# A change to a kernel

A Trainium2 kernel in raw Bass. Each change is traced through the code before it is run; then its result is given, and at the end why.

## The inputs

From the reference program:

~~~python
kernel_name = 'mk_conv_seq_d2_conv_nchw1024_r2_ce673d'
~~~

The reference program's inputs, by name, type and shape:

~~~text
x: float32 [32, 512, 14, 14]
L0_conv_w1: float32 [128, 512, 1, 1]
L0_conv_b1: float32 [128]
L0_conv_g1: float32 [128]
L0_conv_be1: float32 [128]
L0_conv_w2: float32 [128, 128, 3, 3]
L0_conv_b2: float32 [128]
L0_conv_g2: float32 [128]
L0_conv_be2: float32 [128]
L0_conv_w3: float32 [512, 128, 1, 1]
L0_conv_b3: float32 [512]
L0_conv_g3: float32 [512]
L0_conv_be3: float32 [512]
L0_conv_residual_scale: float32 [1]
L1_conv_w1: float32 [128, 512, 1, 1]
L1_conv_w2: float32 [128, 128, 3, 3]
L1_conv_w3: float32 [512, 128, 1, 1]
L1_conv_bias1b: float32 [1]
L1_conv_bias2a: float32 [1]
L1_conv_bias2b: float32 [1]
L1_conv_bias3a: float32 [1]
L1_conv_bias3b: float32 [1]
L1_conv_rscale: float32 [1]
L1_conv_rbias: float32 [1]
~~~

## The kernel

This version passes the check below. Parts that the changes do not touch are left out, as marked.

~~~python
from contextlib import ExitStack
import concourse.bass as bass
from concourse import mybir
F32 = mybir.dt.float32
F32R = mybir.dt.float32r
BF16 = mybir.dt.bfloat16
ALU = mybir.AluOpType
ACT = mybir.ActivationFunctionType
AXIS = mybir.AxisListType
P = 128
IMAGES, CHANNELS, H, W = 32, 512, 14, 14
CT = CHANNELS // P
# ... lines 13 to 17 left out
N = HALF * RW
NQ = 2 * N
TAPS = 9
U3 = 12
WT = CT + TAPS + CT
BANK = 512
BANKS = 8
EPS = 1e-5
TINY = 1e-30
COUNT = float(IMAGES * H * W)
XQ = 4
XS = 4
AT = 4
LAG = 3
CHUNKS = Q * NQ // P
BATCHES = -(-CHUNKS // 4)
B1, G1, BE1, B2, G2, BE2, B3, G3, BE3, NPAR = 0, 1, 2, 3, 4, 5, 6, 10, 14, 18
RES_SCALE, RSCALE, RBIAS, BIAS1B, BIAS2A, BIAS2B, BIAS3A, BIAS3B, NSC = 0, 1, 2, 3, 4, 5, 6, 7, 8
def build(nc, x_in, w0_in, w1_in, w3t_in, par_in, scal_in, out):
    with ExitStack() as ctx:
# ... lines 38 to 43 left out
        XB = 4 * CT * N
        x_at = region(U * XB)
        y_at = region(4 * Q * NQ)
        work_at = region(56896)
# ... lines 48 to 52 left out
        assert at <= nc.sbuf_usable_end, (at, nc.sbuf_usable_end)
        def place(name, shape, dtype, offset):
            return nc.alloc_sbuf_tensor_at(name, shape, dtype, offset=offset)
        x = place("x", [P, U, CT, N], F32, x_at)
        y = place("y", [P, Q, NQ], F32, y_at)
        xs0 = [(place(f"xh0_{s}", [P, CT, N], F32R, work_at + 2 * s * XB),
                place(f"xl0_{s}", [P, CT, N], F32R, work_at + (2 * s + 1) * XB)) for s in range(XS)]
        raw = place("raw", [P, CT + TAPS, P], F32, work_at + 2 * XS * XB)
        VB = 4 * 4 * N
        VK = ("vf", "vh")
        v0f, v0l, v0h = ([place(f"{n}0_{b}", [P, 4, N], d, work_at + (2 * b + k) * VB) for b in range(2)]
                         for n, d, k in (("vf", F32, 0), ("vl", F32R, 0), ("vh", F32R, 1)))
        PB = 4 * 2 * (HALF + 1) * RW
        a1p = [place(f"a1p_{b}", [P, 2, (HALF + 1) * RW], F32, work_at + 4 * VB + b * PB) for b in range(2)]
        raw1_at = work_at + 4 * VB + 2 * PB
        raw1 = place("raw1", [P, WT, P], F32, raw1_at)
        us1 = place("us1", [P, 2, 3 * P], F32, raw1_at + 4 * WT * P)
        raw3_at = raw1_at + 4 * (WT + 6) * P
        raw3 = place("raw3", [P, CT, P], F32, raw3_at)
        ident = place("ident", [P, P], F32, raw3_at + 4 * CT * P)
        squares = place("squares", [P, NQ], F32, raw3_at + 4 * (CT + 3) * P)
# ... lines 74 to 80 stand in the diff
        a0l = place("a0l", [P, 2, (HALF + 1) * RW], F32R, work_at + 4 * VB)
        assert (AT * 4 + 4) * 8 * P + 4 * NQ <= 4 * XB
        xh = place("xh", [P, CT, NQ], F32R, work_at)
        xl = place("xl", [P, CT, NQ], F32R, work_at + 2 * XB)
        t1p = a1p[0]
        v_at = work_at + 4 * XB + PB
        v_places = (v_at, y_at)
        vf, vl, vh = ([place(f"{n}1_{b}", [P, 4, N], d, v_places[b] + k * VB) for b in range(2)]
                      for n, d, k in (("vf", F32, 0), ("vl", F32R, 0), ("vh", F32R, 1)))
        t2_at = v_at + 2 * VB
        t2f = place("t2f", [P, NQ], F32, t2_at)
        t2h = place("t2h", [P, NQ], F32R, t2_at + 4 * NQ)
# ... lines 93 to 99 stand in the diff
        wu0, wu1 = halves("wu0", U3, wu_at), halves("wu1", U3, wu_at)
        wc, wd = halves("wc", CT, wc_at), halves("wd", CT, wd_at)
        us0 = place("us0", [P, 2, 3 * P], F32, wu_at + 4 * (U3 + 6) * P)
        def small(name, *shape, dtype=F32):
            nonlocal small_at
            n = 1
            for d in shape:
                n *= d
            t = place(name, [P, *shape], dtype, small_at)
            small_at += 32 * -(-4 * n // 32)
            return t
        par, scal = small("par", NPAR), small("scal", NSC)
        stats, tail_stats = small("stats", U - 1, 6), small("tail_stats", 9)
        sum2s, square2s = small("sum2s", U), small("square2s", Q + 1)
        total2, mean2, rest2 = small("total2", 2), small("mean2", 1), small("rest2", 2)
        mv = small("mv", 2)
        eps = small("eps", 1)
        scale1, shift1, scale2, shift2 = (small(n, 1) for n in ("scale1", "shift1", "scale2", "shift2"))
        scale3, shift3 = small("scale3", CT), small("shift3", CT)
        g3s, be3s = small("g3s", CT), small("be3s", CT)
        one, minus_mean = small("one", 1), small("minus_mean", 1)
        var_eps, std, r0, vrr, gr, mean_off = (small(n, CT) for n in ("var_eps", "std", "r0", "vrr", "gr", "mean_off"))
        minus_off = small("minus_off", CT)
        mean3, square3, moment3 = small("mean3", CT), small("square3", CT), small("moment3", CT)
        asum, amean = small("asum", Q + 1), small("amean", 1)
        half_g = small("half_g", 2 + CT)
        sp = small("sp", 8)
        bias_t1, bias_t2, bias_y = small("bias_t1", 1), small("bias_t2", 1), small("bias_y", 1)
        warm = place("warm", [P, N], BF16, small_at)
        small_at += 2 * N
        assert small_at <= at
        ps = ctx.enter_context(nc.psum_tensor("ps", [P, BANKS, BANK], F32))
        def sem(name):
            return ctx.enter_context(nc.semaphore(name))
        par_loaded, w0_loaded, w0u_loaded, w03_loaded, w1_loaded, w3t_loaded = (
            sem(n) for n in ("par_loaded", "w0_loaded", "w0u_loaded", "w03_loaded", "w1_loaded", "w3t_loaded"))
        x_tiles_loaded = [[sem(f"x{u}_loaded{c}") for c in range(CT)] for u in range(XQ)]
        x_loaded = [sem(f"x_loaded{i}") for i in range(XQ)]
        out_stored = sem("out_stored")
        one_ready, half_ready, warm_ready, ident_ready, pad_ready = (
            sem(n) for n in ("one_ready", "half_ready", "warm_ready", "ident_ready", "pad_ready"))
        dve_done, pool_done = sem("dve_done"), sem("pool_done")
        w1h_ready, w1l_ready, us0_ready, u0h_ready, u0l_ready, u0m_ready = (
            sem(n) for n in ("w1h_ready", "w1l_ready", "us0_ready", "u0h_ready", "u0l_ready", "u0m_ready"))
        wch_ready, wcl_ready, wdh_ready, wah_ready, wb_ready = (
            sem(n) for n in ("wch_ready", "wcl_ready", "wdh_ready", "wah_ready", "wb_ready"))
        xth_ready, xtl_ready = (
            sem(n) for n in ("xth_ready", "xtl_ready"))
        xh0_ready, xl0_ready, conv1_done, y1_ready, stats_done = (
            sem(n) for n in ("xh0_ready", "xl0_ready", "conv1_done", "y1_ready", "stats_done"))
        var_ready, std_ready, bn_ready, mean_ready = (sem(n) for n in ("var_ready", "std_ready", "bn_ready", "mean_ready"))
        rows_ready, first_ready, firsth_ready, firstl_ready = (
            sem(n) for n in ("rows_ready", "first_ready", "firsth_ready", "firstl_ready"))
        a1_ready, v0_ready, v0h_ready, v0l_ready, conv2_done = (
            sem(n) for n in ("a1_ready", "v0_ready", "v0h_ready", "v0l_ready", "conv2_done"))
        y2a_ready, y2b_ready, y2e_ready, y2_ready, square_ready = (
            sem(n) for n in ("y2a_ready", "y2b_ready", "y2e_ready", "y2_ready", "square_ready"))
        scale_ready, shift_ready, a0_ready, mean3_ready = (sem(n) for n in ("scale_ready", "shift_ready", "a0_ready", "mean3_ready"))
# ... lines 158 to 165 stand in the diff
            sem(n) for n in ("xh_ready", "xl_ready", "b_done", "t1_ready", "v_ready"))
        vh_ready, vl_ready, m_done, ta_ready, tb_ready = (
            sem(n) for n in ("vh_ready", "vl_ready", "m_done", "ta_ready", "tb_ready"))
        t2_ready, t2h_ready, t2l_ready, d_done, sum_ready, y_ready = (
            sem(n) for n in ("t2_ready", "t2h_ready", "t2l_ready", "d_done", "sum_ready", "y_ready"))
        unit_ready, unith_ready, unitl_ready = (sem(n) for n in ("unit_ready", "unith_ready", "unitl_ready"))
        block = ctx.enter_context(nc.Block())
        def y_unit(u):
            return y[:, u // 2, (u % 2) * N:(u % 2 + 1) * N]
# ... lines 175 to 184 left out
        def into_padded(buf):
            start = flat(buf[:, :, :])
            step = (HALF + 1) * RW + RW
            return bass.AP(tensor=start.tensor, offset=start.offset, ap=[list(start.ap[0]), [step, 2], [1, N]])
# ... lines 189 to 197 left out
        def quads_of(batch):
            return min((4 * batch + 4) * P - 1, CHUNKS * P - 1) // NQ + 1
        def chunks(batch):
            return range(4 * batch, min(4 * batch + 4, CHUNKS))
        SY, SZ, SX, SW = 0, 2, 4, 6
        def slot_m(q, k):
            return (SY if q % 2 else SX) + k if k < 2 else SW + k - 2
        def slot_a(q, c):
            if q < 2:
                return (SY, SZ, SX, SW)[c]
            if q == 2:
                return (SZ, SW)[c % 2]
            return SY if q % 2 else SX
        def slot_b(q):
# ... lines 212 to 217 stand in the diff
            return (a2h, a2l) if q in (Q - 3, Q - 1) else (t2h, t2l)
        @block.sync
        def _(sync):
            def load_x(u):
                sync.dma_start(x[:, u, :, :], x_in[:, u, :, :]).then_inc(x_loaded[u % XQ], 16)
            sync.dma_start(raw[:, 0:CT], w0_in[:, 0:CT]).then_inc(w0_loaded, 16)
            for c in (0, 2):
                sync.dma_start(x[:, 0, c, :], x_in[:, 0, c, :]).then_inc(x_tiles_loaded[0][c], 16)
            for u in range(1, XQ):
# ... lines 227 to 232 left out
                else:
                    sync.wait_ge(*landed(u - XQ))
                load_x(u)
            sync.dma_start(raw[:, CT:CT + TAPS], w0_in[:, CT:CT + TAPS]).then_inc(w0u_loaded, 16)
            sync.dma_start(par[:, :], par_in).then_inc(par_loaded, 16)
            sync.dma_start(scal[:, :], scal_in.rearrange("(a n) -> a n", a=1).to_broadcast([P, NSC])).then_inc(par_loaded, 16)
            sync.wait_ge(xl0_ready, whole_units(U - 2))
            sync.wait_ge(conv1_done, U)
            sync.dma_start(raw3[:, :, :], w0_in[:, CT + TAPS:WT]).then_inc(w03_loaded, 16)
            sync.dma_start(raw1[:, :, :], w1_in).then_inc(w1_loaded, 16)
            sync.wait_ge(conv2_done, 4 * Q)
            sync.dma_start(w3t[:, :, :], w3t_in).then_inc(w3t_loaded, 16)
            for q in range(Q - 3):
                sync.wait_ge(y_ready, 2 * q + 2)
                sync.dma_start(out[:, 2 * q:2 * q + 2, :, :], x[:, 2 * q:2 * q + 2, :, :]).then_inc(out_stored, 16)
            for u in (U - 6, U - 5):
                sync.wait_ge(y_ready, u + 1)
                sync.dma_start(out[:, u, :, :], x[:, u, :, :]).then_inc(out_stored, 16)
            for c in range(CT):
                sync.wait_ge(y_ready, U - 4 + c + 1)
                sync.dma_start(out[:, U - 4:U - 2, c, :], x_quad(Q - 2, c)).then_inc(out_stored, 16)
            finished = U - 4 + CT
            for u, tiles in ((U - 1, (0, 2)), (U - 1, (2, 4)), (U - 2, (0, 2)), (U - 2, (2, 3)), (U - 2, (3, 4))):
# ... lines 256 to 260 left out
        def _(pool):
            steps = [0]
            def chain(instruction):
                steps[0] += 1
                instruction.then_inc(pool_done, 1)
                pool.wait_ge(pool_done, steps[0])
            def split_low(low, full, high):
                return nc.gpsimd.tensor_tensor(low, full, high.bitcast(F32), ALU.subtract)
            pool.wait_ge(w0u_loaded, 16)
            g0, g1, g2 = (flat(raw[:, CT + 3 * i:CT + 3 * i + 3, :]) for i in range(3))
            chain(nc.gpsimd.tensor_tensor(us0[:, 0], g0, g2, ALU.add))
            chain(nc.gpsimd.tensor_tensor(us0[:, 1], us0[:, 0], g1, ALU.subtract))
# ... lines 273 to 281 left out
            chain(nc.gpsimd.memset(ident[:, :], 1.0))
# ... lines 283 to 288 left out
            split_low(wc[1][:, :, :], raw3[:, :, :], wc[0][:, :, :]).then_inc(wcl_ready, 1)
            pool.wait_ge(a2_act, 2)
            chain(nc.gpsimd.tensor_copy(a0h[:, :, :], pair(y[:, 0, :])))
            split_low(into_padded(a0l), pair(y[:, 0, :]), a0h[:, :, :]).then_inc(a0_ready, 1)
# ... lines 293 to 295 left out
            chain(nc.gpsimd.tensor_tensor(us1[:, 0], g0, g2, ALU.add))
            chain(nc.gpsimd.tensor_tensor(us1[:, 1], us1[:, 0], g1, ALU.subtract))
            chain(nc.gpsimd.tensor_tensor(us1[:, 0], us1[:, 0], g1, ALU.add))
# ... lines 299 to 302 left out
            chain(nc.gpsimd.tensor_copy(wu1[0][:, 6:12, :].rearrange("p b n -> p (b n)"), flat(us1[:, :, :])))
            def low_a2(q):
                pool.wait_ge(a2h_ready, q)
                high, low = halves_a(q)
                split_low(low[:, :], y[:, q, :], high[:, :]).then_inc(a2l_ready, 1)
            def high_a2(q):
                pool.wait_ge(a_done, CT * (q - 1))
# ... lines 310 to 313 left out
            pool.wait_ge(scale_ready, 1)
            nc.gpsimd.tensor_tensor(ul_outer, outer, uh_outer.bitcast(F32), ALU.subtract)
            pool.wait_ge(wcl_ready, 1)
# ... lines 317 to 319 left out
            nc.gpsimd.tensor_tensor(wu1[1][:, 6:12, :].rearrange("p b n -> p (b n)"), flat(us1[:, :, :]),
                                    wu1[0][:, 6:12, :].rearrange("p b n -> p (b n)").bitcast(F32), ALU.subtract).then_inc(wb_ready, 1)
# ... lines 322 to 328 left out
        def _(act):
# ... lines 330 to 334 left out
            nc.scalar.activation(wa0[0][:, :, :], raw[:, 0:CT], ACT.Copy).then_inc(w1h_ready, 1)
            def split_high(u):
# ... lines 337 to 340 left out
                if u in TILED:
                    for c in range(1, CT):
                        if u < XQ:
                            act.wait_ge(*tile_landed(u, c))
                        nc.scalar.activation(xs0[u % XS][0][:, c, :], x[:, u, c, :], ACT.Copy).then_inc(xth_ready, 1)
                else:
                    nc.scalar.activation(xs0[u % XS][0][:, 1:CT, :], x[:, u, 1:CT, :], ACT.Copy).then_inc(xh0_ready, 1)
            def evacuate1(u):
                act.wait_ge(conv1_done, u + 1)
                nc.scalar.activation(y_unit(u), ps[:, u % XS, 0:N], ACT.Copy).then_inc(y1_ready, 1)
# ... lines 351 to 357 left out
            nc.scalar.activation(wu0[0][:, 0:6, :].rearrange("p (a b) n -> p a b n", a=2),
                                 raw[:, CT:CT + TAPS, :].rearrange("p (a b) n -> p a b n", a=3)[:, 0:3:2], ACT.Copy).then_inc(u0h_ready, 1)
            evacuate1(U - 2)
            act.wait_ge(us0_ready, 1)
            nc.scalar.activation(flat(wu0[0][:, 6:12, :]), flat(us0[:, :, :]), ACT.Copy).then_inc(u0h_ready, 1)
            def square_root(n, w=1):
                act.wait_ge(var_ready, n)
# ... lines 365 to 367 left out
                nc.scalar.activation(std[:, 0:w], var_eps[:, 0:w], ACT.Sqrt).then_inc(std_ready, 1)
# ... lines 369 to 372 left out
            def normalise1(q):
# ... lines 374 to 377 left out
                nc.scalar.activation(into_padded(a1p[q % 2]), pair(y[:, q, :]), ACT.Relu,
                                     bias=shift1[:, 0:1], scale=scale1[:, 0:1]).then_inc(a1_ready, 1)
            def v0_high(q, k):
                act.wait_ge(v0_ready, 2 * (q - 1) + k + 1)
                part = slice(2 * k, 2 * k + 2)
                nc.scalar.activation(v0h[q % 2][:, part, :], v0f[q % 2][:, part, :], ACT.Copy).then_inc(v0h_ready, 1)
            def evacuate2(q):
                bank = 4 * (q % 2)
                if q == Q - 1:
                    act.wait_ge(conv2_done, 4 * q + 1)
                    nc.scalar.activation(y[:, q, N:NQ], ps[:, bank + 2, 0:N], ACT.Copy, scale=0.5)
                    nc.scalar.activation(y[:, q, 0:N], ps[:, bank + 2, 0:N], ACT.Copy, scale=0.5).then_inc(y2a_ready, 1)
                    return
                act.wait_ge(conv2_done, 4 * q + 2)
                nc.scalar.activation(y[:, q, N:NQ], ps[:, bank, 0:N], ACT.Copy, scale=-1.0)
                nc.scalar.activation(y[:, q, 0:N], ps[:, bank + 1, 0:N], ACT.Copy).then_inc(y2a_ready, 1)
            def square2(q):
# ... lines 395 to 397 left out
                nc.scalar.activation(squares[:, :], y[:, q, :], ACT.Square, accum_out=square2s[:, q:q + 1]).then_inc(square_ready, 1)
            def square2_last(i, k):
# ... lines 400 to 402 left out
                nc.scalar.activation(squares[:, part], y[:, Q - 1, part], ACT.Square, accum_out=square2s[:, Q - 1 + i:Q + i]).then_inc(square_ready, 1)
# ... lines 404 to 406 left out
            def first_high(k):
                act.wait_ge(first_ready, k + 1)
                nc.scalar.activation(v0h[0][:, k, :], v0f[0][:, k, :], ACT.Copy).then_inc(firsth_ready, 1)
# ... lines 410 to 414 left out
            for q in range(Q):
# ... lines 416 to 431 left out
                if q == 4:
                    act.wait_ge(w03_loaded, 16)
                    nc.scalar.activation(wc[0][:, :, :], raw3[:, :, :], ACT.Copy).then_inc(wch_ready, 1)
                if q == 5:
                    act.wait_ge(w1_loaded, 16)
                    nc.scalar.activation(wd[0][:, :, :], raw1[:, CT + TAPS:WT, :], ACT.Copy).then_inc(wdh_ready, 1)
                if q == 6:
                    nc.scalar.activation(wa1[0][:, :, :], raw1[:, 0:CT, :], ACT.Copy).then_inc(wah_ready, 1)
# ... lines 440 to 445 left out
            def normalise2_first():
                for k, part in enumerate((slice(0, FIRST), slice(FIRST, NQ))):
                    nc.scalar.activation(y[:, 0, part], y[:, 0, part], ACT.Relu, bias=shift2[:, 0:1], scale=scale2[:, 0:1],
                                         accum_out=asum[:, k * Q:k * Q + 1]).then_inc(a2_act, 1)
            def normalise2(q):
                nc.scalar.activation(y[:, q, :], y[:, q, :], ACT.Relu, bias=shift2[:, 0:1], scale=scale2[:, 0:1],
                                     accum_out=asum[:, q:q + 1]).then_inc(a2_act, 1)
            def turned_high(i):
                act.wait_ge(turned, i + 1)
                if i >= AT:
                    act.wait_ge(moments_done, i - AT + 1)
                k = len(chunks(i))
                nc.scalar.activation(at3[i % AT][:, 0:k, 0:P], ps[:, i % 4, 0:k * P].rearrange("p (k n) -> p k n", k=k), ACT.Copy).then_inc(th_ready, 1)
# ... lines 459 to 467 left out
                    normalise2(ACT_RELU[4])
            def high_a2(q):
                if q in POOL_RELU:
                    act.wait_ge(a2_dve, POOL_RELU.index(q) + 1)
                else:
                    act.wait_ge(a2_act, ACT_RELU.index(q) + 2)
                if q > 1:
                    act.wait_ge(a_done, CT * q)
                nc.scalar.activation(halves_a(q)[0][:, :], y[:, q, :], ACT.Copy).then_inc(a2h_ready, 1)
# ... lines 477 to 485 stand in the diff
            for c in range(CT):
                nc.scalar.activation(shift3[:, c:c + 1], minus_off[:, c:c + 1], ACT.Identity,
                                     bias=be3s[:, c:c + 1], scale=scale3[:, c:c + 1]).then_inc(shift_ready, 1)
            def relu1(q, c):
                if q == 0:
                    act.wait_ge(shift_ready, c + 1)
                act.wait_ge(s_ready, CT * q + c + 1)
                nc.scalar.activation(x_quad(q, c), x_quad(q, c), ACT.Relu, bias=shift3[:, c:c + 1]).then_inc(x1_ready, 1)
            def high_x(q, k):
# ... lines 495 to 498 left out
                nc.scalar.activation(xh[:, part, :].rearrange("p c (u n) -> p c u n", u=2),
                                     x[:, 2 * q:2 * q + 2, part, :].rearrange("p u c n -> p c u n"), ACT.Copy).then_inc(xh_ready, 1)
            def fill_t1(q):
# ... lines 502 to 504 left out
                nc.scalar.activation(into_padded(t1p), ps[:, slot_b(q):slot_b(q) + 2, 0:N], ACT.Identity, bias=bias_t1[:, 0:1]).then_inc(t1_ready, 1)
            def high_v(q, k):
                act.wait_ge(v_ready, 2 * q + k + 1)
                part = slice(2 * k, 2 * k + 2)
                nc.scalar.activation(vh[q % 2][:, part, :], vf[q % 2][:, part, :], ACT.Copy).then_inc(vh_ready, 1)
            def evacuate_m(q):
# ... lines 511 to 513 left out
                nc.scalar.activation(t2f[:, N:NQ], ps[:, slot_m(q, 0), 0:N], ACT.Copy, scale=-1.0)
                nc.scalar.activation(t2f[:, 0:N], ps[:, slot_m(q, 1), 0:N], ACT.Copy).then_inc(ta_ready, 1)
            def high_t2(q):
                act.wait_ge(t2_ready, q + 1)
                if q == 0:
                    act.wait_ge(a_done, CT * 3)
                elif q == Q - 3:
                    act.wait_ge(a_done, CT * Q)
# ... lines 522 to 531 left out
            def evacuate_last():
                act.wait_ge(m_done, 4 * (Q - 1) + 1)
                act.wait_ge(t2l_ready, Q - 1)
                for k in range(2):
                    last = nc.scalar.activation(t2f[:, k * N:k * N + N], ps[:, SW, 0:N], ACT.Identity, scale=0.5, bias=bias_t2[:, 0:1])
                last.then_inc(ta_ready, 1)
            def high_unit(i, k):
# ... lines 539 to 542 left out
                nc.scalar.activation(halves_t2(Q - 1)[0][:, part], t2f[:, part], ACT.Copy).then_inc(unith_ready, 1)
# ... lines 544 to 611 left out
        def _(dve):
            steps = [0]
            def chain(instruction):
                steps[0] += 1
                instruction.then_inc(dve_done, 1)
                dve.wait_ge(dve_done, steps[0])
            nc.vector.memset(warm[:, :], 0.0).then_inc(warm_ready, 1)
            nc.vector.memset(one[:, :], 1.0).then_inc(one_ready, 1)
            nc.vector.memset(eps[:, :], EPS)
            nc.vector.memset(tail_stats[:, 0:1], float((U - 1) * N))
            dve.wait_ge(w1h_ready, 1)
            nc.vector.tensor_tensor(wa0[1][:, :, :], raw[:, 0:CT], wa0[0][:, :, :].bitcast(F32), ALU.subtract).then_inc(w1l_ready, 1)
            def split_low(u):
                if u in TILED:
                    for c in range(1, CT):
                        dve.wait_ge(xth_ready, 3 * TILED.index(u) + c)
                        nc.vector.tensor_tensor(xs0[u % XS][1][:, c, :], x[:, u, c, :], xs0[u % XS][0][:, c, :].bitcast(F32),
                                                ALU.subtract).then_inc(xtl_ready, 1)
                else:
                    dve.wait_ge(xh0_ready, whole_units(u))
                    nc.vector.tensor_tensor(xs0[u % XS][1][:, 1:CT, :], x[:, u, 1:CT, :], xs0[u % XS][0][:, 1:CT, :].bitcast(F32),
                                            ALU.subtract).then_inc(xl0_ready, 1)
# ... lines 634 to 647 left out
            nc.vector.tensor_tensor(u0l_outer, raw[:, CT:CT + TAPS, :].rearrange("p (a b) n -> p a (b n)", a=3)[:, 0:3:2],
                                    u0h_outer.bitcast(F32), ALU.subtract).then_inc(u0l_ready, 1)
            gather1(U - 2)
            dve.wait_ge(stats_done, U - 1)
            chain(nc.vector.bn_aggr(tail_stats[:, 1:3], stats[:, :, :].rearrange("p g s -> p (g s)")))
# ... lines 653 to 655 left out
            def scale_shift1(n, half_gamma, beta, scale, shift):
                nc.vector.tensor_scalar(minus_mean[:, :], mean_off[:, 0:1], -1.0, None, ALU.mult)
                dve.wait_ge(var_ready, n)
                chain(nc.vector.reciprocal(r0[:, 0:1], var_eps[:, 0:1]))
                dve.wait_ge(std_ready, n)
                nc.vector.scalar_tensor_tensor(gr[:, 0:1], r0[:, 0:1], std[:, 0:1], half_gamma, ALU.mult, ALU.mult)
                chain(nc.vector.scalar_tensor_tensor(vrr[:, 0:1], r0[:, 0:1], std[:, 0:1], std[:, 0:1], ALU.mult, ALU.mult))
                chain(nc.vector.scalar_tensor_tensor(scale, vrr[:, 0:1], -3.0, gr[:, 0:1], ALU.add, ALU.mult))
                nc.vector.scalar_tensor_tensor(shift, scale, minus_mean[:, 0:1], beta, ALU.mult, ALU.add).then_inc(bn_ready, 1)
                dve.wait_ge(bn_ready, n)
            def batch_norm(n, bias, half_gamma, beta, scale, shift):
                nc.vector.bn_aggr(mv[:, :], tail_stats[:, :]).then_inc(var_ready, 1)
                dve.wait_ge(var_ready, n)
                nc.vector.tensor_scalar(var_eps[:, 0:1], mv[:, 1:2], EPS, None, ALU.add)
                chain(nc.vector.scalar_tensor_tensor(mean_off[:, 0:1], mv[:, 0:1], bias, bias, ALU.add, ALU.subtract))
                scale_shift1(n, half_gamma, beta, scale, shift)
            def col(c, w=1):
                return par[:, c:c + w]
            dve.wait_ge(half_ready, 2)
            dve.wait_ge(stats_done, U)
            batch_norm(1, col(B1), half_g[:, 0:1], col(BE1), scale1[:, :], shift1[:, :])
            def transform(sums, rows, k, done):
                if k == 0:
                    nc.vector.tensor_tensor(sums[:, 0:2, :], padded(rows)[:, :, 0:N], padded(rows)[:, :, RW:RW + N], ALU.subtract).then_inc(done, 1)
                else:
                    even, odd = even_odd(rows)
                    nc.vector.tensor_tensor(sums[:, 2, :], even, odd, ALU.add)
                    nc.vector.tensor_tensor(sums[:, 3, :], odd, even, ALU.subtract).then_inc(done, 1)
# ... lines 684 to 689 left out
            def v0_low(q, k):
                dve.wait_ge(v0h_ready, 2 * (q - 1) + k + 1)
                part = slice(2 * k, 2 * k + 2)
                nc.vector.tensor_tensor(v0l[q % 2][:, part, :], v0f[q % 2][:, part, :], v0h[q % 2][:, part, :].bitcast(F32),
                                        ALU.subtract).then_inc(v0l_ready, 1)
# ... lines 695 to 701 left out
            def y2_mix(q):
# ... lines 703 to 705 left out
                nc.vector.scalar_tensor_tensor(y[:, q, N:NQ], m, -0.5, y[:, q, N:NQ], ALU.mult, ALU.add)
                nc.vector.scalar_tensor_tensor(y[:, q, 0:N], m, 0.5, y[:, q, 0:N], ALU.mult, ALU.add).then_inc(y2b_ready, 1)
            def y2_unit(q, k):
# ... lines 709 to 711 left out
                nc.vector.scalar_tensor_tensor(y[:, q, part], ps[:, 4 * (q % 2) + 1 - k, 0:N], -1.0 if k else 1.0, y[:, q, part], ALU.mult, ALU.add,
                                               accum_out=sum2s[:, 2 * q + 1 - k:2 * q + 2 - k]).then_inc(y2e_ready if k else y2_ready, 1)
            def y2_last(q):
# ... lines 715 to 717 left out
                nc.vector.scalar_tensor_tensor(y[:, q, 0:N], m, 0.5, y[:, q, 0:N], ALU.mult, ALU.add,
                                               accum_out=sum2s[:, 2 * q:2 * q + 1])
                nc.vector.scalar_tensor_tensor(y[:, q, N:NQ], m, -0.5, y[:, q, N:NQ], ALU.mult, ALU.add,
                                               accum_out=sum2s[:, 2 * q + 1:2 * q + 2]).then_inc(y2_ready, 1)
            def first_low(k):
                dve.wait_ge(firsth_ready, k + 1)
                nc.vector.tensor_tensor(v0l[0][:, k, :], v0f[0][:, k, :], v0h[0][:, k, :].bitcast(F32), ALU.subtract).then_inc(firstl_ready, 1)
            for k in range(2):
                dve.wait_ge(rows_ready, k + 1)
                rows = padded(a1p[0])[:, k, :]
                nc.vector.tensor_tensor(v0f[0][:, k, :], rows[:, 0:N], rows[:, RW:RW + N], ALU.subtract).then_inc(first_ready, 1)
# ... lines 729 to 732 left out
            nc.vector.tensor_tensor(v0f[0][:, 3, :], odd, even, ALU.subtract).then_inc(first_ready, 1)
# ... lines 734 to 739 left out
            for q in range(Q):
# ... lines 741 to 748 left out
                if q == 1:
# ... lines 750 to 752 left out
                    chain(nc.vector.tensor_scalar(sp[:, 4:5], sp[:, 2:3], -1.0, TINY, ALU.add, ALU.add))
                    chain(nc.vector.reciprocal(sp[:, 5:6], sp[:, 4:5]))
                if q == 2:
                    dve.wait_ge(sp_log, 1)
                    chain(nc.vector.scalar_tensor_tensor(sp[:, 6:7], sp[:, 3:4], TINY, sp[:, 5:6], ALU.add, ALU.mult))
                    chain(nc.vector.tensor_tensor(sp[:, 4:5], sp[:, 6:7], sp[:, 1:2], ALU.mult))
                    chain(nc.vector.scalar_tensor_tensor(sp[:, 7:8], s_, 0.0, sp[:, 4:5], ALU.max, ALU.add))
                    nc.vector.tensor_scalar(g3s[:, :], par[:, G3:G3 + CT], sp[:, 7:8], None, ALU.mult)
                    chain(nc.vector.tensor_scalar(be3s[:, :], par[:, BE3:BE3 + CT], sp[:, 7:8], None, ALU.mult))
                    chain(nc.vector.tensor_scalar(half_g[:, 2:2 + CT], g3s[:, :], -0.5, None, ALU.mult))
                if q == 3:
                    nc.vector.tensor_tensor(bias_t1[:, :], sc(BIAS1B), sc(BIAS2A), ALU.add)
                    nc.vector.tensor_tensor(bias_t2[:, :], sc(BIAS2B), sc(BIAS3A), ALU.add)
                    chain(nc.vector.scalar_tensor_tensor(bias_y[:, :], sc(BIAS3B), sc(RSCALE), sc(RBIAS), ALU.mult, ALU.add))
# ... lines 767 to 769 left out
            chain(nc.vector.reduce_sum(total2[:, 0:1], sum2s[:, 0:U - 1], AXIS.X))
            dve.wait_ge(square_ready, Q - 1)
            chain(nc.vector.reduce_sum(total2[:, 1:2], square2s[:, 0:Q - 1], AXIS.X))
            chain(nc.vector.tensor_scalar(total2[:, 1:2], total2[:, 1:2], 1.0 / COUNT, None, ALU.mult))
            y2_unit(Q - 1, 0)
            dve.wait_ge(y2_ready, Q)
            chain(nc.vector.tensor_scalar(mean2[:, 0:1], sum2s[:, U - 1:U], total2[:, 0:1], 1.0 / COUNT, ALU.add, ALU.mult))
            chain(nc.vector.scalar_tensor_tensor(rest2[:, 0:1], mean2[:, 0:1], mean2[:, 0:1], total2[:, 1:2], ALU.mult, ALU.subtract))
            dve.wait_ge(square_ready, Q)
            nc.vector.scalar_tensor_tensor(rest2[:, 1:2], square2s[:, Q - 1:Q], 1.0 / COUNT, rest2[:, 0:1], ALU.mult, ALU.subtract)
            nc.vector.scalar_tensor_tensor(mean_off[:, 0:1], mean2[:, 0:1], col(B2), col(B2), ALU.add, ALU.subtract).then_inc(mean_ready, 1)
            dve.wait_ge(mean_ready, 1)
            dve.wait_ge(square_ready, Q + 1)
            chain(nc.vector.scalar_tensor_tensor(var_eps[:, 0:1], square2s[:, Q:Q + 1], 1.0 / COUNT, rest2[:, 1:2], ALU.mult, ALU.add))
            nc.vector.tensor_scalar(var_eps[:, 0:1], var_eps[:, 0:1], 0.0, EPS, ALU.max, ALU.add).then_inc(var_ready, 1)
            scale_shift1(2, half_g[:, 1:2], col(BE2), scale2[:, :], shift2[:, :])
            def turned_low(i):
                dve.wait_ge(th_ready, i + 1)
                k = len(chunks(i))
                nc.vector.tensor_tensor(at3[i % AT][:, 0:k, P:2 * P], ps[:, i % 4, 0:k * P].rearrange("p (k n) -> p k n", k=k),
                                        at3[i % AT][:, 0:k, 0:P].bitcast(F32), ALU.subtract).then_inc(tl_ready, 1)
            def rectify2(j):
                q = POOL_RELU[j]
                dve.wait_ge(affine_done, j + 1)
                nc.vector.tensor_scalar(y[:, q, :], y[:, q, :], 0.0, 0.0, ALU.max, ALU.add, asum[:, q:q + 1]).then_inc(a2_dve, 1)
            rectify2(0)
            rectify2(1)
            for i in range(BATCHES):
                turned_low(i)
                if i == 3:
                    rectify2(2)
# ... lines 801 to 813 stand in the diff
            chain(nc.vector.tensor_tensor(var_eps[:, :], moment3[:, :], square3[:, :], ALU.subtract))
            nc.vector.tensor_scalar(var_eps[:, :], var_eps[:, :], 0.0, EPS, ALU.max, ALU.add).then_inc(var_ready, 1)
            dve.wait_ge(var_ready, 3)
            chain(nc.vector.reciprocal(vrr[:, :], var_eps[:, :]))
            nc.vector.tensor_tensor(mean3[:, :], mean3[:, :], col(B3, CT), ALU.add)
            chain(nc.vector.tensor_tensor(gr[:, :], vrr[:, :], half_g[:, 2:2 + CT], ALU.mult))
            nc.vector.tensor_tensor(minus_off[:, :], col(B3, CT), mean3[:, :], ALU.subtract).then_inc(mean_ready, 1)
            dve.wait_ge(std_ready, 3)
            chain(nc.vector.tensor_tensor(r0[:, :], std[:, :], vrr[:, :], ALU.mult))
            nc.vector.tensor_tensor(gr[:, :], gr[:, :], std[:, :], ALU.mult)
            chain(nc.vector.tensor_tensor(vrr[:, :], r0[:, :], std[:, :], ALU.mult))
            nc.vector.scalar_tensor_tensor(scale3[:, :], vrr[:, :], -3.0, gr[:, :], ALU.add, ALU.mult).then_inc(scale_ready, 1)
            dve.wait_ge(scale_ready, 1)
            def sum1(q, c):
                dve.wait_ge(a_done, CT * q + c + 1)
                bank = slot_a(q, c)
                nc.vector.scalar_tensor_tensor(x_quad(q, c), ps[:, bank:bank + 2, 0:N], scale3[:, c:c + 1], x_quad(q, c),
                                               ALU.mult, ALU.add).then_inc(s_ready, 1)
            def low_x(q, c):
                dve.wait_ge(xh_ready, 2 * (q - 1) + c // 2 + 1)
                nc.vector.tensor_tensor(pair(xl[:, c, :]), x_quad(q, c), pair(xh[:, c, :]).bitcast(F32), ALU.subtract).then_inc(xl_ready, 1)
# ... lines 835 to 842 left out
            def v_low(q, k):
                dve.wait_ge(vh_ready, 2 * q + k + 1)
                part = slice(2 * k, 2 * k + 2)
                nc.vector.tensor_tensor(vl[q % 2][:, part, :], vf[q % 2][:, part, :], vh[q % 2][:, part, :].bitcast(F32),
                                        ALU.subtract).then_inc(vl_ready, 1)
            def t2_sum(q):
                dve.wait_ge(m_done, 4 * q + 3)
                dve.wait_ge(ta_ready, q + 1)
                nc.vector.scalar_tensor_tensor(pair(t2f[:, :]), twice(ps[:, SW, 0:N]), 0.5, pair(t2f[:, :]), ALU.mult, ALU.add).then_inc(tb_ready, 1)
            def t2_last(q):
                dve.wait_ge(m_done, 4 * q + (2 if q == Q - 1 else 4))
                dve.wait_ge(*((ta_ready, Q) if q == Q - 1 else (tb_ready, q + 1)))
                nc.vector.scalar_tensor_tensor(t2f[:, 0:N], ps[:, SW + 1, 0:N], 0.5, t2f[:, 0:N], ALU.mult, ALU.add)
                nc.vector.scalar_tensor_tensor(t2f[:, N:NQ], ps[:, SW + 1, 0:N], -0.5, t2f[:, N:NQ], ALU.mult, ALU.add).then_inc(t2_ready, 1)
            def low_t2(q):
                dve.wait_ge(t2h_ready, q + 1)
                high, low = halves_t2(q)
                nc.vector.scalar_tensor_tensor(low[:, :], t2f[:, :], bias_t2[:, 0:1], high[:, :].bitcast(F32), ALU.add, ALU.subtract).then_inc(t2l_ready, 1)
# ... lines 861 to 871 left out
            def low_odd():
                dve.wait_ge(unith_ready, 1)
                high, low = halves_t2(Q - 1)
                nc.vector.tensor_tensor(low[:, N:NQ], t2f[:, N:NQ], high[:, N:NQ].bitcast(F32), ALU.subtract).then_inc(unitl_ready, 1)
# ... lines 876 to 967 left out
        def _(pe):
# ... lines 969 to 971 left out
            def three(bank, w, t, h, l, start, stop):
                for i, (a, v) in enumerate(((w[0], h), (w[0], l), (w[1], h))):
                    last = nc.tensor.matmul(ps[:, bank, 0:N], a[:, t, :], v, start=start and i == 0, stop=stop and i == 2)
                return last
            def unit1(u):
# ... lines 977 to 979 left out
                for i, c in enumerate((1, 0, 3, 2) if u == 0 else (0,)):
                    pe.wait_ge(*tile_landed(u, c))
                    last = nc.tensor.matmul(ps[:, bank, 0:N], raw[:, c, :], x[:, u, c, :], start=i == 0, stop=u == 0 and i == CT - 1)
                if u > 0:
                    for c in range(1, CT):
# ... lines 985 to 989 left out
                        for i, (a, v) in enumerate(((wa0[0], h), (wa0[1], h), (wa0[0], l))):
                            last = nc.tensor.matmul(ps[:, bank, 0:N], a[:, c, :], v, start=False, stop=c == CT - 1 and i == 2)
                last.then_inc(conv1_done, 1)
# ... lines 993 to 1000 left out
            def tile(bank, w, t, h, l, start, stop, low_ready):
# ... lines 1002 to 1006 left out
                for k in range(2):
                    last = nc.tensor.matmul(ps[:, bank + k, 0:N], w[0][:, t, :], l[:, k * N:k * N + N], start=False, stop=stop)
                return last
            WINDOW = (1, 0, 2)
# ... lines 1011 to 1017 left out
            def product(bank, wu, k, h, l):
                for i, dw in enumerate(WINDOW):
                    for j, (part, v) in enumerate(((0, h), (0, l), (1, h))):
                        last = window(bank, wu, k, dw, part, v, i + j == 0, i + j == 4)
                return last
            for k in range(4):
# ... lines 1024 to 1032 left out
                for dw in WINDOW:
                    last = window(k, wu0, k, dw, 0, v0l[0], False, dw == WINDOW[-1])
                last.then_inc(conv2_done, 1)
# ... lines 1036 to 1043 left out
            def turn(i):
                if i >= 4:
                    pe.wait_ge(tl_ready, i - 3)
                for k, j in enumerate(chunks(i)):
                    q = ((j + 1) * P - 1) // NQ
                    if k == 0 or (j * P - 1) // NQ < q:
# ... lines 1050 to 1053 left out
                    last = nc.tensor.transpose(ps[:, i % 4, k * P:(k + 1) * P], y[:, :, :].rearrange("p q n -> p (q n)")[:, j * P:(j + 1) * P], ident[:, :])
                last.then_inc(turned, 1)
            def moments(i):
                pe.wait_ge(tl_ready, i + 1)
                for k, j in enumerate(chunks(i)):
                    last = nc.tensor.matmul(ps[:, 4, 0:2 * P], at3[i % AT][:, k, 0:P], at3[i % AT][:, k, :], start=j == 0, stop=j == CHUNKS - 1)
                last.then_inc(moments_done, 1)
            pe.wait_ge(y2_ready, Q)
            pe.wait_ge(ident_ready, 1)
            for i in range(BATCHES):
                turn(i)
                if i == 0:
                    keep_warm(3, BANKS - 1)
                if i >= LAG:
                    moments(i - LAG)
            for i in range(BATCHES - LAG, BATCHES):
                moments(i)
            def whole(bank, weight, parts, start, stop):
# ... lines 1072 to 1086 stand in the diff
                    pe.wait_ge(s_ready, c + 1)
                elif q == 2:
                    pe.wait_ge(s_ready, (6, 8, 9, 10)[c])
                elif q > 2:
                    if c == 0:
                        pe.wait_ge(t1_ready, q - 1)
# ... lines 1093 to 1111 stand in the diff
                        pe.wait_ge(s_ready, CT + 1)
                    pe.wait_ge(x1_ready, c + 1)
                    whole(slot_b(q), raw1[:, c, :], (x[:, 0, c, :], x[:, 1, c, :]), c == 0, c == CT - 1).then_inc(b_done, 1)
                    return
                if q == 1 and c == 0:
                    pe.wait_ge(wb_ready, 1)
                if q == 1 and c == 0:
                    pe.wait_ge(t1_ready, 1)
                if q > 1 and c == 0:
# ... lines 1121 to 1124 left out
            def conv_m(q, k):
# ... lines 1126 to 1144 left out
                for dw in WINDOW:
                    last = window(bank, wu1, k, dw, 0, vl[q % 2], False, dw == WINDOW[-1])
                last.then_inc(m_done, 1)
            def conv_d(q, c):
# ... lines 1149 to 1171 left out
                high, low = halves_t2(q)
                tile(slot_d(q, c), wd, c, high, low, True, True, (t2l_ready, q + 1)).then_inc(d_done, 1)
            def conv_d_unit(i, k, c):
# ... lines 1175 to 1179 left out
                high, low = halves_t2(Q - 1)
# ... lines 1181 to 1185 left out
                nc.tensor.matmul(ps[:, bank, 0:N], wd[0][:, c, :], low[:, part], start=False, stop=True).then_inc(d_done, 1)
            for c in range(CT):
                conv_a(1, c)
            conv_a(2, 0)
            conv_b(0, 0)
            conv_b(0, 1)
            conv_a(2, 1)
            conv_b(0, 2)
            conv_b(0, 3)
            conv_a(2, 2)
            conv_a(2, 3)
            for c in range(CT):
                conv_b(1, c)
            for t in range(Q - 1):
                for c in range(CT):
                    conv_m(t, c)
                    if t + 3 < Q:
                        conv_a(t + 3, c)
# ... lines 1204 to 1250 left out
~~~

## The check

Each version is built for the chip and then run in the instruction-level simulator with its race detector on. The run must end, and the outputs must be finite and agree with the reference within bounds. A version can fail by a data race, a semaphore race, a deadlock, NaN or inf, wrong values, a read of memory that it has not written, or a refusal by the build. The simulator fills memory that was never written with NaN and refuses most reads of bytes that still belong to an earlier tile.

## Change 1, to the kernel above

~~~diff
--- before.py
+++ after.py
@@ -74,7 +74,7 @@
         assert raw3_at + 4 * (CT + 3) * P + 4 * NQ <= work_at + 56896
         at3 = [place(f"at3_{b}", [P, 4, 2 * P], F32R, work_at + b * 4 * 8 * P) for b in range(AT)]
         hh = place("hh", [P, P], F32, raw3_at + 4 * (CT + 1) * P)
-        smat = place("smat", [P, P], F32, raw3_at + 4 * (CT + 2) * P)
+        smat = place("smat", [P, P + 1], F32, raw3_at + 4 * (CT + 2) * P)
         w3t = place("w3t", [P, CT, P], F32, work_at + AT * 4 * 8 * P)
         z = place("z", [P, CT, P], F32, work_at + (AT * 4 + 2) * 8 * P)
         a0h = place("a0h", [P, 2, N], F32R, work_at + (AT * 4 + 4) * 8 * P)
@@ -93,7 +93,7 @@
         t2l = place("t2l", [P, NQ], F32R, t2_at + 8 * NQ)
         a2h = place("a2h", [P, NQ], F32R, t2_at + 12 * NQ)
         a2l = place("a2l", [P, NQ], F32R, t2_at + 16 * NQ)
-        assert t2_at + 20 * NQ <= work_at + 56896 and raw3_at + 4 * (CT + 3) * P <= t2_at + 12 * NQ
+        assert t2_at + 20 * NQ <= work_at + 56896 and raw3_at + 4 * ((CT + 3) * P + 1) <= t2_at + 12 * NQ
         def halves(name, n, offset):
             return (place(name + "h", [P, n, P], F32R, offset), place(name + "l", [P, n, P], F32R, offset + 4 * n * P))
         wa0, wa1 = halves("wa0", CT, wa_at), halves("wa1", CT, wa_at)
@@ -158,8 +158,7 @@
         sp_ready, sp_exp, sp_log = sem("sp_ready"), sem("sp_exp"), sem("sp_log")
         a2_act, affine_done, a2_dve, asum_ready = (sem(n) for n in ("a2_act", "affine_done", "a2_dve", "asum_ready"))
         turned, th_ready, tl_ready, moments_done = (sem(n) for n in ("turned", "th_ready", "tl_ready", "moments_done"))
-        hh_ready, smat_ready, t_done, m3_done = (
-            sem(n) for n in ("hh_ready", "smat_ready", "t_done", "m3_done"))
+        hh_ready, smat_ready, t_done = (sem(n) for n in ("hh_ready", "smat_ready", "t_done"))
         a2h_ready, a2l_ready, a_done, s_ready, x1_ready = (
             sem(n) for n in ("a2h_ready", "a2l_ready", "a_done", "s_ready", "x1_ready"))
         xh_ready, xl_ready, b_done, t1_ready, v_ready = (
@@ -212,6 +211,8 @@
             return SY if q % 2 or q == 0 else SX
         def slot_d(q, c):
             return {Q - 4: (SZ, SX, SZ, SX), Q - 3: (SZ, SY, SZ, SX), Q - 2: (SZ, SX, SZ, SX), Q - 1: (SW, SZ, SX, SY)}.get(q, (SZ,) * CT)[c]
+        def by_output(n):
+            return ps[:, SW:SW + 2, :].rearrange("p b (h n) -> p (b h) n", h=2)[:, :, n]
         def halves_a(q):
             return (t2h, t2l) if q == 2 else (a2h, a2l)
         def halves_t2(q):
@@ -477,9 +478,9 @@
             high_a2(1)
             act.wait_ge(moments_done, BATCHES)
             nc.scalar.activation(hh[:, :], ps[:, 4, 0:P], ACT.Copy).then_inc(hh_ready, 1)
-            act.wait_ge(m3_done, 1)
-            nc.scalar.activation(mean3[:, :], ps[:, 6, 0:CT], ACT.Copy)
-            nc.scalar.activation(square3[:, :], ps[:, 6, 0:CT], ACT.Square).then_inc(mean3_ready, 1)
+            act.wait_ge(t_done, CT)
+            nc.scalar.activation(mean3[:, :], by_output(P), ACT.Copy)
+            nc.scalar.activation(square3[:, :], by_output(P), ACT.Square).then_inc(mean3_ready, 1)
             square_root(3, CT)
             act.wait_ge(mean_ready, 2)
             act.wait_ge(scale_ready, 1)
@@ -801,13 +802,13 @@
             dve.wait_ge(a2_act, len(ACT_RELU) + 1)
             dve.wait_ge(a2_dve, len(POOL_RELU))
             chain(nc.vector.reduce_sum(amean[:, :], asum[:, :], AXIS.X))
-            nc.vector.tensor_scalar(amean[:, :], amean[:, :], 1.0 / COUNT, None, ALU.mult).then_inc(asum_ready, 1)
+            nc.vector.tensor_scalar(smat[:, P:P + 1], amean[:, :], 1.0 / COUNT, None, ALU.mult).then_inc(asum_ready, 1)
             dve.wait_ge(hh_ready, 1)
-            nc.vector.scalar_tensor_tensor(smat[:, :], ps[:, 4, P:2 * P], 2.0, hh[:, :], ALU.mult, ALU.add).then_inc(smat_ready, 1)
+            nc.vector.scalar_tensor_tensor(smat[:, 0:P], ps[:, 4, P:2 * P], 2.0, hh[:, :], ALU.mult, ALU.add).then_inc(smat_ready, 1)
             dve.wait_ge(w3t_loaded, 16)
-            dve.wait_ge(t_done, 1)
             for c in range(CT):
-                last = nc.vector.scalar_tensor_tensor(z[:, c, :], ps[:, 7, c * P:(c + 1) * P], 1.0 / COUNT, w3t[:, c, :],
+                dve.wait_ge(t_done, c + 1)
+                last = nc.vector.scalar_tensor_tensor(z[:, c, :], ps[:, SW + c // 2, c % 2 * 2 * P:c % 2 * 2 * P + P], 1.0 / COUNT, w3t[:, c, :],
                                                       ALU.mult, ALU.mult, accum_out=moment3[:, c:c + 1])
             chain(last)
             dve.wait_ge(mean3_ready, 1)
@@ -1072,15 +1073,9 @@
                 for k in range(2):
                     last = nc.tensor.matmul(ps[:, bank + k, 0:N], weight, parts[k], start=start, stop=stop)
                 return last
+            def conv_a0(c, k):
+                return three(slot_a(0, c) + k, wc, c, a0h[:, k, :], into_padded(a0l)[:, k, :], True, True)
             def conv_a(q, c):
-                if q == 0:
-                    pe.wait_ge(wcl_ready, 1)
-                    pe.wait_ge(a0_ready, 1)
-                    low = into_padded(a0l)
-                    for k in range(2):
-                        last = three(slot_a(q, c) + k, wc, c, a0h[:, k, :], low[:, k, :], True, True)
-                    last.then_inc(a_done, 1)
-                    return
                 if c == 0:
                     pe.wait_ge(a2h_ready, q)
                 if q == 1:
@@ -1093,19 +1088,20 @@
                     else:
                         pe.wait_ge(s_ready, CT * q + c)
                 tile(slot_a(q, c), wc, c, *halves_a(q), True, True, (a2l_ready, q)).then_inc(a_done, 1)
+            pe.wait_ge(wcl_ready, 1)
+            pe.wait_ge(a0_ready, 1)
+            conv_a0(0, 0)
             pe.wait_ge(asum_ready, 1)
-            for c in range(CT):
-                last = nc.tensor.matmul(ps[:, 6, c:c + 1], raw3[:, c, :], amean[:, :], start=True, stop=True)
-            last.then_inc(m3_done, 1)
             pe.wait_ge(smat_ready, 1)
             for c in range(CT):
-                last = nc.tensor.matmul(ps[:, 7, c * P:(c + 1) * P], raw3[:, c, :], smat[:, :], start=True, stop=True)
-            last.then_inc(t_done, 1)
-            conv_a(0, 0)
-            conv_a(0, 1)
-            conv_a(0, 2)
-            pe.wait_ge(var_ready, 3)
-            conv_a(0, 3)
+                nc.tensor.matmul(ps[:, SW + c // 2, c % 2 * 2 * P:c % 2 * 2 * P + P + 1], raw3[:, c, :], smat[:, :],
+                                 start=True, stop=True).then_inc(t_done, 1)
+            conv_a0(0, 1).then_inc(a_done, 1)
+            for c in range(1, CT):
+                if c == 3:
+                    pe.wait_ge(var_ready, 3)
+                conv_a0(c, 0)
+                conv_a0(c, 1).then_inc(a_done, 1)
             def conv_b(q, c):
                 if q == 0:
                     if c == 0:
~~~

### Trace

1. Hunks in order.
   - `smat` grows from [P, P] to [P, P + 1] at `raw3_at + 4 * (CT + 2) * P`, and the bound assertion gains 4 bytes.
   - `m3_done` goes; `hh_ready`, `smat_ready` and `t_done` stay.
   - `by_output(n)` is a new strided view of banks 6 and 7.
   - ACT now waits `t_done` >= CT and reads `by_output(P)` into `mean3` and `square3`.
   - DVE writes the scaled mean to `smat[:, P:P + 1]`, writes the matrix to `smat[:, 0:P]`, and reads z's source from banks 6 and 7 with a `t_done` wait per c.
   - PE: `conv_a0(c, k)` replaces the q == 0 branch, and `conv_a0(0, 0)` moves ahead of `asum_ready`. Four 129-column matmuls replace the two groups, each incrementing `t_done`.

2. Space for the new column. The sizes consistent with COUNT = 6272 and the printed regions are N = 392, NQ = 784, Q = 8, XB = VB = 6272, PB = 3584. Then `raw3_at` is `work_at` + 44032, `smat` starts at +47104 and ends at +47620. `t2_at` is +41216 and `t2_at + 12 * NQ` is +50624, so the assertion holds. The last 4 bytes fall on the first word of `squares` (+47616), and also in `t2l` (+47488). Could a square still be landing there? DVE passes `dve.wait_ge(square_ready, Q + 1)` before scale 2, long before the column write, so all nine ACT squares are complete. `t2l` as half of `halves_a(2)` is filled only after `a_done` >= CT, which follows the PE reads of `smat`. The overlap is ordered.

3. Who writes column P before PE reads it? `nc.vector.tensor_scalar(smat[:, P:P + 1], amean[:, :], ...)` increments `asum_ready`, after `chain(nc.vector.reduce_sum(amean...))`. Columns 0 to 127 are covered by `smat_ready`. PE waits for both. `raw3` is read by PE after `wcl_ready`, and Pool's instruction behind it reads the loaded `raw3`, so the load is covered too.

4. Arithmetic and addresses. For c = 0, 1, 2, 3 the outputs are bank 6 columns 0..128, bank 6 columns 256..384, bank 7 columns 0..128, bank 7 columns 256..384. All stay inside 512 columns. Each group is one matmul with start and stop, so the second start in a bank clears bits of a finished group only; the Trainium skill's PSUM page says bits are cleared, not data. `by_output(128)` merges (b h) into four entries of step 256 and picks 128, 384, 640, 896: exactly the mean columns of c = 0..3. Both sources are PSUM, legal for ACT and DVE, and each instruction has one PSUM tensor input. Values are right.

5. Early `conv_a0(0, 0)`. It writes bank 0, last used by transpose batch 12 (CHUNKS = 49, BATCHES = 13). Is bank 0 still being read? `moments(12)` has waited `tl_ready` >= 13, and `turned_low` follows `turned_high` through `th_ready`, so both readers are finished. `a0_ready` and `wcl_ready` come from Pool, and the printed Pool lines before them need only `a2_act` >= 2 and earlier weight loads. No printed line makes these depend on the moved matmul. `a_done` still counts 4 for q = 0: one for c = 0 and three in the loop.

6. `conv_a0(3, *)` overwrites banks 6 and 7 after `var_ready` >= 3. That increment follows DVE's `chain(last)` over z and `dve.wait_ge(mean3_ready, 1)`, and `mean3_ready` is on the later ACT read. Both readers are done, so this reuse closes.

7. Are DVE's z reads kept apart from PE's writes in the same bank? PE issues, with no wait between them:
   `nc.tensor.matmul(ps[:, SW + c // 2, ...], ...).then_inc(t_done, 1)` for c = 0, 1, 2, 3.
   DVE runs `dve.wait_ge(t_done, c + 1)` and then reads `ps[:, SW + c // 2, ...]`.
   First trip: after the c = 0 matmul completes, `t_done` = 1 and DVE may read bank 6 columns 0..127. At the same time PE writes bank 6 columns 256..384 for c = 1. DVE has only waited for 1, and PE waits for nothing from DVE. The columns are disjoint, but the bank and all four quadrants are the same.
   Middle trip c = 2: `t_done` = 3 lets DVE read bank 7 columns 0..127 while PE's c = 3 matmul writes bank 7 columns 256..384.
   Last trip, c = 3: all matmuls of the set are done. PE's next work is bank 1, then 2 to 5, so that trip is free of PE.
   The Trainium skill's PSUM page states that a TensorE write and a VectorE access to one bank and quadrant collide even at disjoint columns, and that guarding must be by bank and quadrant. The removed form waited for all four matmuls before the first read, so that guard left with `t_done` >= 1 at the end of the set.

8. Could DVE be late enough to hide it? DVE's preceding waits are `smat_ready`'s own instruction and `w3t_loaded`, the latter issued after `conv2_done` and likely landed. Nothing holds DVE beyond `t_done` >= 1, and PE is streaming c = 1 at that moment. An overlap is the normal schedule, and no order exists in any case.

9. ACT beside DVE. ACT passes `t_done` >= 4 and reads banks 6 and 7 through `by_output(P)`, while DVE may still be reading bank 6 or 7 for z. DVE joins ACT only after z, at `mean3_ready`. Previously the mean sat in bank 6 and z's source in bank 7. The same PSUM page counts ScalarE-read with VectorE-read as a collision too, so this is a second unordered pair.

10. Weighing. Space, values, counts and waits for liveness close. The unordered same-bank accesses of step 7 come first in time, at c = 1's write against c = 0's read, with step 9 following. Whether they count rests on bank granularity rather than bytes, which leaves some chance of passing. The forecast is a PSUM bank conflict reported as a data race.

Verdict before the run: it fails with a data race (chance of passing: 27 in 100).

### Result

The version failed with a data race.

~~~text
PsumBankConflict: PSUM bank conflict (core 0): DVE READ(ps) and the earlier PE WRITE(ps) both use PSUM bank 6, partitions 0-31, and nothing orders them: the earlier instruction is PE instruction #607 and engine DVE is only synchronized with PE instructions through #606.
Prior Instruction I-2367 :  PE Matmult out=[dt.float32@ps_set+3328:[[4096, 128], [1, 129]]] in=[dt.float32@smat_78_set:[[129, 128], [1, 129]], dt.float32@raw3_70_set+128:[[512, 128], [1, 128]]] start_tensor_calc=True stop_tensor_calc=True tile_size=(128, 128) tile_position=(0, 0)  update:S[t_done]++1
Current Instruction I-1239 : DVE TensorScalarPtr wait:S[t_done]>=1 out=[dt.float32@z_80_set:[[512, 128], [1, 128]], dt.float32@moment3_139_set:[[4, 128], [1, 1]]] in=[dt.float32@ps_set+3072:[[4096, 128], [1, 128]], 0.00015943877551020407, dt.float32@w3t_79_set:[[512, 128], [1, 128]]] op0=AluOpType.mult reverse0=False op1=AluOpType.mult reverse1=False apply_transpose=False is_tensor_scalar_addr=False is_scalar_tensor_tensor=True is_tensor_tensor_scan=False negate_second_output=False 
~~~

## Trying a fix

Step 7 found it: offset 3072 in I-1239 is DVE's c = 0 read, offset 3328 in I-2367 is PE's c = 1 write, #607, both in bank 6. Step 9's ACT reads need ordering too: `mean3_ready` before the z loop supplies both, since ACT waits `t_done` >= CT.

~~~diff
--- before.py
+++ after.py
@@ -807,10 +807,9 @@
             nc.vector.scalar_tensor_tensor(smat[:, 0:P], ps[:, 4, P:2 * P], 2.0, hh[:, :], ALU.mult, ALU.add).then_inc(smat_ready, 1)
             dve.wait_ge(w3t_loaded, 16)
+            dve.wait_ge(mean3_ready, 1)
             for c in range(CT):
-                dve.wait_ge(t_done, c + 1)
                 last = nc.vector.scalar_tensor_tensor(z[:, c, :], ps[:, SW + c // 2, c % 2 * 2 * P:c % 2 * 2 * P + P], 1.0 / COUNT, w3t[:, c, :],
                                                       ALU.mult, ALU.mult, accum_out=moment3[:, c:c + 1])
             chain(last)
-            dve.wait_ge(mean3_ready, 1)
             chain(nc.vector.tensor_tensor(var_eps[:, :], moment3[:, :], square3[:, :], ALU.subtract))
             nc.vector.tensor_scalar(var_eps[:, :], var_eps[:, :], 0.0, EPS, ALU.max, ALU.add).then_inc(var_ready, 1)
~~~

All four matmuls precede ACT's two reads, and both reads precede DVE's first z read, so banks 6 and 7 have one user at a time. `square3` stays guarded by the same, earlier wait. ACT needs only `t_done` there, so no cycle arises. PE's reuse still follows `var_ready` >= 3. The remaining risk is a fault in the early `conv_a0(0, 0)` or the `squares` overlap, hidden until now; both look ordered. Chance of passing: 86 in 100.

The patched version passed the check.

The run confirms that waiting for `mean3_ready` before the z loop satisfies the check, and no second fault was reported behind it; the patched version was not run on a chip. The patch cures the fault and also orders ACT before DVE on banks 6 and 7, though no run tested that pair alone. It gives up DVE's start on bank 6 while PE still fills bank 7; the merged mean column stays.

## Why change 1 failed

The deciding rule, in the Trainium skill's PSUM page, is that two engines must be ordered per bank and quadrant, even at disjoint columns. In the original kernel the increment stood after all four matmuls into bank 7, `dve.wait_ge(t_done, 1)` stood before the loop, and ACT read the means from bank 6.

The PSUM page says such an overlap on trn2 raises `PSUM_COLLISION` and can return wrong data, so a chip run would be harmed whenever the accesses coincide. No chip run was made.

The trace in hindsight. The forecast was right, and step 7 decided it. One false step is step 8, "DVE's preceding waits are `smat_ready`'s own instruction". That instruction is DVE's own and increments `smat_ready`; the waits just before are `hh_ready` >= 1 and `w3t_loaded` >= 16. Its "normal schedule" is a guess about timing. In step 2 the `t2l` bound names `a_done` >= CT, from the printed Pool `high_a2`; which engine calls it for q = 2 is left out. Step 10's doubt about bank granularity is settled by the message. Step 9's ACT and DVE pair is not in the message, which reports only the PE and DVE pair. The patched version orders both pairs at once, so its pass does not show whether the check would have reported step 9's pair.

To carry over. When a single completion wait is split into per-item waits, check which PSUM bank each item shares: each of another engine's accesses to that bank and quadrant, reads included, must be ordered before or after the read, even at disjoint columns.
